# A change to a kernel

A Trainium2 kernel in raw Bass. Each change is traced through the code before it is run; then its result is given, and at the end why.

## The inputs

The reference program's inputs, by name, type and shape:

~~~text
x: float32 [4, 256, 256]
ctx_512: float32 [4, 256, 64]
g_xattn: float32 [2]
g_ffn: float32 [2]
L0_xattn_Wq: float32 [64, 64]
L0_xattn_Wk: float32 [64, 64]
L0_xattn_gamma_raw: float32 []
L0_ffn_gate_w: float32 [64, 256]
L0_ffn_w13: float32 [64, 256, 256]
L0_ffn_w2: float32 [64, 256, 128]
L1_xattn_Wq: float32 [256, 256]
L1_xattn_Wkv_expand: float32 [512, 64]
L1_xattn_Wout: float32 [256, 256]
L1_ffn_gate_w: float32 [8, 256]
L1_ffn_w_gate: float32 [8, 128, 256]
L1_ffn_w_up: float32 [8, 128, 256]
L1_ffn_w_down: float32 [8, 256, 128]
L1_ffn_sh_gate: float32 [256, 256]
L1_ffn_sh_up: float32 [256, 256]
L1_ffn_sh_down: float32 [256, 256]
L1_ffn_se_gate_w: float32 [1, 256]
~~~

## The kernel

This version passes the check below. Parts that the changes do not touch are left out, as marked.

~~~python
from contextlib import ExitStack
import concourse.bass as bass
from concourse import mybir
F32 = mybir.dt.float32
BF16 = mybir.dt.bfloat16
I32 = mybir.dt.int32
F32R = mybir.dt.float32r
ACT = mybir.ActivationFunctionType
ALU = mybir.AluOpType
AX = mybir.AxisListType
ds = bass.ds
P = 128
B, N, D = 4, 256, 256
DC = 64
T = B * N
TT = T // P
BT = N // P
KC = D // P
E0, TOP0 = 64, 8
# ... lines 20 to 23 left out
SKIP = 65536.0
# ... lines 25 to 27 left out
KTH = int(N * 0.3)
ROUNDS = (KTH + 7) // 8
NH, HD = 16, 16
HP = 32
HG, GH = NH * HP // P, P // HP
HS = 64
UNITS = NH * HS // P
E1 = 8
NF = E1 + 2
EPS = 1e-5
RSQRT_GUESS = float(0x5F3759DF)
# ... lines 39 to 44 stand in the diff
    def __init__(self, eng, sem):
        self.eng, self.sem, self.n = eng, sem, 0
    def done(self, ins):
        self.n += 1
        ins.then_inc(self.sem, 1)
    def wait(self, behind=0):
        self.eng.wait_ge(self.sem, self.n - behind)
    def end(self):
        self.wait()
        self.eng.sem_clear(self.sem)
        self.n = 0
def gated_block(nc, xs, ys, x, ctxT, raw, wqk0, gate0, wexp, wq1, wk1, wv1, wo1, gate1, wgu1, wd1, spread, cf, cb, out):
    with ExitStack() as ctx:
        def sb(name, shape, dt=F32):
            return ctx.enter_context(nc.sbuf_tensor(name, shape, dt))
        def sem(name):
            return ctx.enter_context(nc.semaphore(name))
        X = sb("X", [P, TT, D])
        CT = sb("CT", [DC, T])
        WQK0 = sb("WQK0", [DC, 2, P])
        GATE0 = sb("GATE0", [P, KC, E0])
# ... lines 66 to 77 left out
        CF = sb("CF", [P, P + NH + BT * E0])
        ident, sel_head = CF[:, 0:P], CF[:, P:P + NH]
        slot_base = CF[:, P + NH:].rearrange("p (t e) -> p t e", t=BT)
        CB = sb("CB", [P, 5, P], BF16)
        identb, mask_qk, mask_kq, before, onesb = (CB[:, i, :] for i in range(5))
        RAW = sb("RAW", [P, 5])
        SC = sb("SC", [P, 8])
        X1 = sb("X1", [P, TT, D])
        MOE = sb("MOE", [P, TT, D])
        K8 = sb("K8", [P, TT, TOP0])
        IDX = sb("IDX", [P, TT, TOP0], I32)
        W8 = sb("W8", [P, TT, TOP0])
        with ExitStack() as early:
            def sb_early(name, shape):
                return early.enter_context(nc.sbuf_tensor(name, shape, F32))
            XNT = sb_early("XNT", [P, KC, T])
            XNA = sb_early("XNA", [P, TT, D])
            C0 = sb_early("C0", [P, TT, E0])
            KEY = sb_early("KEY", [P, TT, E0])
            C0M = sb_early("C0M", [P, TT, E0])
            C0X = sb_early("C0X", [P, TT, E0])
# ... lines 99 to 114 left out
        SIM = sb("SIM", [P, BT, N])
        TH = sb("TH", [P, BT, N])
        WORK = sb("WORK", [P, BT, N])
        TOP = sb("TOP", [P, BT, 8])
        AM = sb("AM", [P, BT, N])
        BASE = sb("BASE", [P, BT, N])
        XW = sb("XW", [P, BT, D])
        XN = sb("XN", [P, BT, D])
        ST = sb("ST", [P, BT, 6])
        MV = sb("MV", [P, BT, 2])
        RS = sb("RS", [P, BT, 8])
        STX = sb("STX", [P, TT, 6])
# ... lines 127 to 150 stand in the diff
        XF = X[:, :, :].rearrange("p t d -> p (t d)")
        OS = XF[:, 0:HG * N].rearrange("p (g n) -> p g n", g=HG)
        ONT = XF[:, HG * N:HG * N + BT * D].rearrange("p (t d) -> p t d", t=BT)
        ON = XF[:, HG * N + BT * D:].rearrange("p (k n) -> p k n", k=KC)
        VA = sb("VA", [P, BT, NH, HP])
        NM = sb("NM", [P, BT, NH])
# ... lines 157 to 167 left out
        PS = ctx.enter_context(nc.psum_tensor("PS", [P, 8, 512], F32))
# ... lines 169 to 171 left out
        psQK = PS[:, 0, :].rearrange("p (a n) -> p a n", a=2)
        psS = PS[:, 1, :].rearrange("p (a n) -> p a n", a=2)
        psT = PS[:, 2, :].rearrange("p (a n) -> p a n", a=2)
        psX = PS[:, 3, :].rearrange("p (a n) -> p a n", a=2)
        psL = PS[:, 4, 0:BT * E0].rearrange("p (a n) -> p a n", a=BT)
        psR = PS[:, 5, 0:BT * E0].rearrange("p (a n) -> p a n", a=BT)
        psN = PS[:, 6, 0:E0]
# ... lines 179 to 187 left out
        ps2 = PS[:, 0:3, :]
        psO = PS[:, 3:5, :].rearrange("p b (g n) -> p (b g) n", g=2)
        psOT = PS[:, 0:2, :].rearrange("p t (h c) -> p t h c", h=NH)
        psNT = PS[:, 2, :].rearrange("p (a n) -> p a n", a=2)
        psY = psV = psX2 = psX3 = PS[:, 4, :].rearrange("p (a n) -> p a n", a=2)
        psG = PS[:, 4, 0:BT * (E1 + 1)].rearrange("p (a n) -> p a n", a=BT)
# ... lines 194 to 203 stand in the diff
            e_gu e_silu e_h e_down e_acc e_out dve_l1 pool_set stored""".split()
        S = {n: sem(n) for n in names}
        w_loaded = [sem(f"w_loaded{i}") for i in range(2)]
        wr_loaded = [sem(f"wr_loaded{i}") for i in range(RING)]
        xe_loaded = [sem(f"xe_loaded{i}") for i in range(XRING)]
        oe_stored = [sem(f"oe_stored{i}") for i in range(3)]
        gathered = [sem(f"gathered{i}") for i in range(BT)]
        def expert_steps(eng, step, first, last):
            for e in first:
                step(0, e)
            with eng.Fori(0, (E0 - 4) // RING) as turn:
# ... lines 215 to 224 left out
        def _(sp):
            sp.dma_start(RAW[:, :], raw.to_broadcast([P, 5])).then_inc(S["loaded_raw"], 16)
            sp.dma_start(CT[:, :], ctxT).then_inc(S["loaded_ctx"], 16)
            sp.dma_start(WQK0[:, :, :], wqk0).then_inc(S["loaded_ctx"], 16)
            sp.dma_start(X[:, :, :], x.rearrange("(t p) d -> p t d", p=P)).then_inc(S["loaded_x"], 16)
            sp.dma_start(CF[:, :], cf).then_inc(S["loaded_gate0"], 16)
            sp.dma_start(GATE0[:, :, :], gate0).then_inc(S["loaded_gate0"], 16)
            sp.dma_start(CB[:, :, :], cb).then_inc(S["loaded_gate0"], 16)
            sp.wait_ge(S["zero_set"], 1)
            for i in range(SLOTS // (8 * P)):
                sp.dma_start(xs[i * 8 * P:(i + 1) * 8 * P, :].rearrange("(p r) d -> p (r d)", p=P), ZERO)\
                  .then_inc(S["zeroed"], 16)
            for dst, src in ((WQ1[:, :, :, :], wq1), (WK1[:, :, :], wk1), (WV1[:, :], wv1), (WO1[:, :, :], wo1),
                             (GATE1[:, :, :], gate1), (SPREADB[:, :, :, :], spread), (WGU1[:, :, :, :, :], wgu1), (WD1[:, :, :], wd1)):
                sp.dma_start(dst, src).then_inc(S["loaded_l1"], 16)
            for i in range(RING):
                sp.dma_start(WR[:, i, :], wexp[i * P:(i + 1) * P, :]).then_inc(wr_loaded[i], 16)
            def load_slots(turn, place):
                e = turn * RING + place
                sp.dma_start(XE[:, place % XRING, :, :], xs[ds(e * CAP, CAP), :].rearrange("(p r) d -> p r d", r=2))\
                  .then_inc(xe_loaded[place % XRING], 16)
            sp.wait_ge(S["scattered"], 16 * TT * TOP0)
            for e in range(XRING):
                load_slots(0, e)
            def step(turn, place):
# ... lines 250 to 254 left out
                if not fixed or 0 <= e - 2 < E0 - RING:
                    sp.wait_ge(S["oe_done"], e - 1)
                    sp.dma_start(WR[:, (place - 2) % RING, :], wexp[ds((e + (RING - 2)) * P, P), :])\
# ... lines 258 to 260 left out
            with sp.Fori(0, 4) as turn:
# ... lines 262 to 268 left out
            sp.wait_ge(S["flag_ready"], 1)
            with sp.If(sp.value_load(FLAG[0:1, 0:1])):
# ... lines 271 to 273 left out
                with sp.Fori(1, E0 // 2) as i:
                    for s in range(2):
                        sp.wait_ge(S["o_done"], (i * 2 + s - 1) * TT)
                        sp.dma_start(WE[:, s, :], wexp[ds(i * (2 * P) + s * P, P), :]).then_inc(w_loaded[s], 16)
            with sp.Fori(0, B) as b:
                sp.wait_ge(S["e_out"], b + 1)
                sp.dma_start(out[ds(b * N, N), :].rearrange("(t p) d -> p t d", p=P), OUT[:, :, :]).then_inc(S["stored"], 16)
# ... lines 281 to 298 stand in the diff
            pool.wait_ge(S["pool_set"], 5)
            nc.gpsimd.tensor_copy(CTB[:, :], CT[:, 0:N]).then_inc(S["e_ctx"], 1)
            pool.wait_ge(S["all_stored"], 1)
            pool.wait_ge(S["general_done"], 1)
            def gather(t):
                for j in range(TOP0):
                    pool.indirect_dma_start(out=GB[:, t % BT, j, :], out_offset=None, in_=ys,
                                            in_offset=bass.IndirectOffsetOnAxis(ap=IDX[:, t, j:j + 1], axis=0),
                                            bounds_check=SLOTS - 1, oob_is_err=False).then_inc(gathered[t % BT], 16)
            for b in range(B):
# ... lines 309 to 312 left out
                if b:
                    pool.wait_ge(S["e_v"], b)
                    nc.gpsimd.tensor_copy(CTB[:, :], CT[:, b * N:(b + 1) * N]).then_inc(S["e_ctx"], 1)
        @block.tensor
        def _(pe):
            mm = nc.tensor.matmul
            pe.wait_ge(S["loaded_ctx"], 32)
# ... lines 320 to 326 stand in the diff
                for t in range(BT):
# ... lines 328 to 366 stand in the diff
                if reused(turn, place, 2):
                    pe.wait_ge(S["xt_copied"], e - 1)
                for k in range(KC):
                    for r in range(2):
                        last = nc.tensor.transpose(psXE[place % 2][:, k, r * SP_:(r + 1) * SP_],
                                                   XE[:, place % XRING, r, k * P:(k + 1) * P], ident[0:SP_, 0:SP_])
                last.then_inc(S["xt_flipped"], 1)
            def gate_up(turn, place):
# ... lines 375 to 380 left out
                for a in range(2):
                    for k in range(KC):
                        last = mm(psGE[place % 2][:, a, :], W13[:, k, a, :], XTE[:, place % 2, k, :], start=(k == 0), stop=(k == KC - 1))
                last.then_inc(S["gue_done"], 1)
            def down_slots(turn, place):
# ... lines 386 to 389 left out
                for r in range(2):
                    last = mm(psOE[place % 2][:, r, :], HE[:, place % 2, r * SP_:(r + 1) * SP_], WR[:, place % RING, 2 * D:3 * D],
# ... lines 392 to 402 left out
            def all_tokens():
                with pe.Fori(0, E0 // 2) as i:
                    for s in range(2):
# ... lines 406 to 408 left out
                        for q in range(2):
                            pe.wait_ge(S["h_done"], (i * 2 + s) * 2 + q)
                            for a in range(2):
                                for k in range(KC):
                                    last = mm(PS[:, a, :], W13[:, k, a, :], XNT[:, k, q * 512:(q + 1) * 512],
# ... lines 414 to 416 left out
                            for t in range(4):
                                n = q * 4 + t
                                if n < 4:
                                    pe.wait_ge(S["o_used"], (i * 2 + s) * TT + (n + 1) - 1)
                                else:
                                    pe.wait_ge(S["o_used"], (i * 2 + s) * TT + n - 3)
                                mm(PS[:, 4 + t, 0:D], HH[:, q, t * P:(t + 1) * P], W2,
                                   start=True, stop=True).then_inc(S["o_done"], 1)
            pe.wait_ge(S["flag_ready"], 1)
# ... lines 426 to 431 left out
            def spread(dst, part, which):
                for g in range(UNITS):
                    for i in range(2):
                        last = mm(dst[:, g, :], SPREAD[:, which + i, g % (UNITS // KC), :], part[:, i, g // (UNITS // KC), :],
                                  start=(i == 0), stop=(i == 1))
                return last
            def keys(b):
                pe.wait_ge(S["e_ctx"], b + 1)
                for m in range(KC):
                    last = mm(psKc[:, m, :], WK1[:, m, :], CTB[:, :], start=True, stop=True)
# ... lines 442 to 470 left out
            def turn(b, f, ahead):
# ... lines 472 to 507 left out
                for t in range(BT):
                    last = nc.tensor.transpose(psM[:, t * P:(t + 1) * P],
                                               NMP[:, t, :, :].rearrange("p a h -> p (a h)").bitcast(F32), ident)
# ... lines 511 to 513 left out
                def average(g):
                    pe.wait_ge(S["e_exp"], b * NH + (g + 1) * GH)
                    for c in range(BT):
                        for j in range(GH):
                            last = mm(psO[j * HP:(j + 1) * HP, g, c * P:N], VA[:, c, g * GH + j, :],
                                      PP[:, g % 2 * GH + j, c * N:N + c * P], start=(c == 0), stop=(c == BT - 1))
                    last.then_inc(S["e_av"], 1)
                for h in range(NH):
# ... lines 522 to 524 left out
                    mm(dst[:, 0:N], KS[:, u, 0:P], QS[:, u, j, :], start=True, stop=False)
                    mm(dst[:, 0:N], SEL[:, h, :], MT[:, :], start=False, stop=False)
                    mm(dst[:, 0:P], identb, mask_kq, start=False, stop=True)
                    mm(dst[:, N:N + P], KS[:, u, P:N], QS[:, u, j, P:N], start=True, stop=False)
                    mm(dst[:, N:N + P], SEL[:, h, :], MT[:, P:N], start=False, stop=False)
                    mm(dst[:, N:N + P], identb, mask_kq, start=False, stop=True).then_inc(S["e_s2"], 1)
# ... lines 531 to 535 left out
                for t in range(BT):
                    for g in range(HG):
                        last = nc.tensor.transpose(PS[:, t, g * P:(g + 1) * P], OS[:, g, t * P:(t + 1) * P], ident)
# ... lines 539 to 541 left out
                for k in range(KC):
                    for t in range(BT):
                        last = nc.tensor.transpose(psNT[:, k, t * P:(t + 1) * P], ONT[:, t, k * P:(k + 1) * P], ident)
# ... lines 545 to 548 left out
                for t in range(BT):
                    for k in range(KC):
                        last = mm(psY[:, t, :], ON[:, k, t * P:(t + 1) * P], WO1[:, k, :], start=(k == 0), stop=(k == KC - 1))
                last.then_inc(S["e_y"], 1)
                if ahead:
                    keys(b + 1)
# ... lines 555 to 559 left out
                for k in range(KC):
                    for t in range(BT):
                        last = nc.tensor.transpose(psX3[:, k, t * P:(t + 1) * P], XN3[:, t, k * P:(k + 1) * P], ident)
                last.then_inc(S["e_flip3"], 1)
                pe.wait_ge(S["e_xt3"], b + 1)
                for t in range(BT):
                    for k in range(KC):
                        last = mm(psG[:, t, :], XB3[:, k * N + t * P:k * N + (t + 1) * P], GATE1[:, k, :], start=(k == 0), stop=(k == KC - 1))
                last.then_inc(S["e_gate"], 1)
            keys(0)
# ... lines 570 to 574 left out
            with pe.Fori(0, B - 2) as f:
                turn(f + 1, f, True)
            turn(B - 1, B - 2, False)
            for c in range(NF):
                chunk(B - 1, c)
            down(B - 1, NF - 1)
        @block.scalar
        def _(act):
            A = nc.scalar
            act.wait_ge(S["loaded_raw"], 16)
            A.activation(SC[:, 0:1], RAW[:, 0:1], ACT.Tanh, scale=0.5).then_inc(S["tanh_done"], 1)
            A.activation(SC[:, 1:5], RAW[:, 1:5], ACT.Tanh).then_inc(S["tanh_done"], 1)
            def scores(b):
# ... lines 588 to 616 stand in the diff
                act.wait_ge(S["xt_flipped"], e + 1)
                if reused(turn, place, 2):
                    act.wait_ge(S["gue_done"], e - 1)
                A.copy(XTE[:, place % 2, :, :], psXE[place % 2]).then_inc(S["xt_copied"], 1)
            def step(turn, place):
                e = turn * RING + place
# ... lines 623 to 627 left out
                A.activation(SGE[:, place % 2, :], psGE[place % 2][:, 0, :], ACT.Silu).then_inc(S["silue_done"], 1)
                if place >= 2:
                    store_slots(turn, place - 2)
            def store_slots(turn, place):
                e = turn * RING + place
                act.wait_ge(S["oe_copied"], e + 1)
                act.dma_start(ys[ds(e * CAP, CAP), :].rearrange("(p r) d -> p r d", r=2), OE[:, place % 3, :, :])\
# ... lines 635 to 639 left out
            def all_tokens():
                with act.Fori(0, E0) as e:
                    for q in range(2):
# ... lines 643 to 645 left out
                        A.activation(SG[:, q, :], PS[:, 0, :], ACT.Silu).then_inc(S["silu_done"], 1)
            act.wait_ge(S["flag_ready"], 1)
# ... lines 648 to 652 left out
            A.copy(WGH[:, :, :, :, :], WGU1[:, :, :, :, :]).then_inc(S["e_wh"], 1)
            A.copy(SPREAD[:, :, :, :], SPREADB[:, :, :, :]).then_inc(S["e_spread"], 1)
            act.wait_ge(S["e_set"], 1)
            def keys_values(b):
                act.wait_ge(S["e_k"], b + 1)
                A.copy(KP[:, 0, :, :], psKc).then_inc(S["e_hi_k"], 1)
                act.wait_ge(S["e_v"], b + 1)
                A.copy(VA[:, :, :, 0:HD], psV.rearrange("p t (h c) -> p t h c", h=NH)).then_inc(S["e_va"], 1)
            def spread_keys(b):
                act.wait_ge(S["e_k_spread"], b + 1)
                A.copy(KS[:, :, :], psK).then_inc(S["e_ks"], 1)
            def chunk(f, c):
# ... lines 665 to 667 left out
                A.activation(SG1[:, c % 2, :], psGU[:, c % 2, 0, :], ACT.Silu).then_inc(S["e_silu"], 1)
            def turn(b, f, ahead):
# ... lines 670 to 674 left out
                A.copy(XB[:, :, :], psX2).then_inc(S["e_xt"], 1)
                A.copy(XR[:, :, :], X2[:, :, :]).then_inc(S["e_xr"], 1)
                fill(1)
                act.wait_ge(S["e_q"], b + 1)
                A.copy(QP[:, 0, :, :], psQc).then_inc(S["e_hi_q"], 1)
                fill(2)
                act.wait_ge(S["e_q_spread"], b + 1)
                for j in range(2):
                    r, g = slice(j * HS, (j + 1) * HS), slice(0, UNITS // 2)
                    A.copy(QS[r, g, j, :], psQ[r, g, :]).then_inc(S["e_qs"], 1)
# ... lines 685 to 687 left out
                A.copy(MT[0:2 * NH, :], psM).then_inc(S["e_mt"], 1)
                fill(7)
                for h in range(NH):
# ... lines 691 to 693 left out
                    A.activation(PP[:, h % (2 * GH), :], ps2[:, h % 3, 0:N + P], ACT.Exp, scale=HEAD_SCALE).then_inc(S["e_exp"], 1)
                act.wait_ge(S["e_av"], (b + 1) * HG)
                A.copy(OS[:, :, :], psO).then_inc(S["e_os"], 1)
# ... lines 697 to 699 left out
                A.copy(ON[:, :, :], psNT).then_inc(S["e_on"], 1)
                if ahead:
# ... lines 702 to 704 left out
                A.copy(XB3[:, :], PS[:, 4, :]).then_inc(S["e_xt3"], 1)
                act.wait_ge(S["e_xt3"], b + 1)
                A.copy(XH.rearrange("p k n -> p (k n)"), XB3[:, :]).then_inc(S["e_xh"], 1)
                act.wait_ge(S["e_gmax"], b + 1)
                for t in range(BT):
                    A.activation(EG[:, t, 0:E1], G14[:, t, 0:E1], ACT.Exp, bias=GS[:, t, 0:1])
                A.activation(EG[:, :, E1:E1 + 1], GS[:, :, 2:3], ACT.Exp, scale=-1.0)
                for t in range(BT):
                    last = A.activation(EG[:, t, E1 + 1:E1 + 2], TP[:, t, 1:2], ACT.Exp, bias=GS[:, t, 0:1])
# ... lines 714 to 717 left out
            with act.Fori(0, B - 2) as f:
                turn(f + 1, f, True)
            turn(B - 1, B - 2, False)
            for c in range(NF):
                chunk(B - 1, c)
        @block.vector
        def _(dve):
            V = nc.vector
            st = Steps(dve, S["dve_scalar"])
            dve.wait_ge(S["tanh_done"], 2)
# ... lines 728 to 740 stand in the diff
                for t in range(tiles):
                    st.done(V.bn_stats(ST[:, t, :], src(t)))
                st.wait()
                for t in range(tiles):
                    st.done(V.bn_aggr(MV[:, t, :], ST[:, t, :]))
                st.wait()
                v, y, h = RS[:, :, 3:4], RS[:, :, 0:1], RS[:, :, 4:5]
                st.done(V.tensor_scalar(v, MV[:, :, 1:2], EPS, None, ALU.add))
                st.wait()
                st.done(V.tensor_scalar(y.bitcast(I32), v.bitcast(I32), -0.5, RSQRT_GUESS, ALU.mult, ALU.add))
                for _ in range(NEWTON):
                    st.wait()
                    st.done(V.scalar_tensor_tensor(h, y, -0.5, y, ALU.mult, ALU.mult))
                    st.wait()
                    st.done(V.tensor_tensor(h, h, v, ALU.mult))
                    st.wait()
                    st.done(V.scalar_tensor_tensor(y, h, 1.5, y, ALU.add, ALU.mult))
                st.wait()
            def norm(st, src, dst):
                norm_stats(st, lambda t: src[:, t, :], ST, MV, RS)
# ... lines 761 to 782 stand in the diff
                        st.done(V.max(TOP[:, t, :], src[:, t, :]))
                    if r < ROUNDS - 1:
# ... lines 785 to 856 stand in the diff
                                        K8[:, t, :].unsqueeze(2).to_broadcast([P, TOP0, E0]), ALU.is_equal))
                st.wait()
                st.done(V.tensor_tensor(EQ[:, :, :], EQ[:, :, :], C0M[:, t:t + 1, :].to_broadcast([P, TOP0, E0]), ALU.mult))
                st.wait()
                st.done(V.tensor_reduce(W8[:, t, :], EQ[:, :, :], AX.X, ALU.add))
            st.end()
# ... lines 863 to 868 left out
            def step(turn, place):
# ... lines 870 to 873 left out
                V.tensor_tensor(HE[:, place % 2, :], SGE[:, place % 2, :], psGE[place % 2][:, 1, :], ALU.mult).then_inc(S["he_done"], 1)
# ... lines 875 to 878 left out
            def all_tokens():
                dve.wait_ge(S["pool_set"], 5)
                with dve.Fori(0, E0) as e:
                    for q in range(2):
                        dve.wait_ge(S["silu_done"], e * 2 + q + 1)
                        if q == 0:
                            dve.wait_ge(S["o_done"], e * TT)
                        V.tensor_tensor(HH[:, q, :], SG[:, q, :], PS[:, 1, :], ALU.mult).then_inc(S["h_done"], 1)
                        for t in range(4):
                            n = q * 4 + t
                            dve.wait_ge(S["o_done"], e * TT + n + 1)
                            V.scalar_tensor_tensor(MOE[:, n, :], PS[:, 4 + t, 0:D], C0X[:, n, ds(e, 1)], MOE[:, n, :],
                                                   ALU.mult, ALU.add).then_inc(S["o_used"], 1)
                dve.wait_ge(S["o_used"], E0 * TT)
# ... lines 893 to 900 left out
            st.done(V.tensor_copy(MT[:, :], ZP[:, 0:1].to_broadcast([P, N])))
            st.done(V.tensor_copy(SEL[:, :, :], sel_head.unsqueeze(2).to_broadcast([P, NH, P])))
            st.end()
            dve.sem_inc(S["e_set"], 1)
            dve.wait_ge(S["e_wh"], 1)
            V.tensor_tensor(WGL[:, :, :, :, :].rearrange("p c k a n -> p (c k a n)"), WGU1[:, :, :, :, :].rearrange("p c k a n -> p (c k a n)"),
                            WGH[:, :, :, :, :].rearrange("p c k a n -> p (c k a n)").bitcast(F32), ALU.subtract).then_inc(S["e_wl"], 1)
            dve.wait_ge(S["e_wl"], 1)
            V.tensor_copy(QS.rearrange("p g j n -> p (g j n)"), ZP[:, 0:1].to_broadcast([P, UNITS * 2 * N])).then_inc(S["e_zeros"], 1)
            dve.wait_ge(S["e_zeros"], 1)
            def combine(st, b, t):
                dve.wait_ge(gathered[t], (b + 1) * (16 * TOP0))
                for j in range(TOP0):
                    if j:
                        st.wait()
                    so_far = X2[:, t, :] if j else MOE[:, ds(b * BT + t, 1), :]
                    ins = V.scalar_tensor_tensor(X2[:, t, :], GB[:, t, j, :], W8[:, ds(b * BT + t, 1), j:j + 1], so_far, ALU.mult, ALU.add)
# ... lines 918 to 921 left out
            def enter(st, b):
                dve.wait_ge(S["gb_used"], b * BT + BT)
                st.done(V.scalar_tensor_tensor(X2[:, :, :], X2[:, :, :], c_ffn0, X1[:, ds(b * BT, BT), :], ALU.mult, ALU.add))
                st.wait()
                norm(st, X2, XN).then_inc(S["e_xn"], 1)
            def split_keys(b):
                dve.wait_ge(S["e_hi_k"], b + 1)
                V.tensor_tensor(KP[:, 1, :, :], psKc, KP[:, 0, :, :].bitcast(F32), ALU.subtract).then_inc(S["e_lo_k"], 1)
            def add_up(f, c):
                dve.wait_ge(S["e_down"], f * NF + c + 1)
                dve.wait_ge(S["e_acc"], f * NF + c)
                for t in range(BT):
                    w = CM[:, t, min(c, E1):min(c, E1) + 1]
                    if c == 0:
                        last = V.tensor_scalar(FA[:, t, :], psW[:, t, :], w, None, ALU.mult)
                    else:
                        last = V.scalar_tensor_tensor(FA[:, t, :], psW[:, t, :], w, FA[:, t, :], ALU.mult, ALU.add)
                last.then_inc(S["e_acc"], 1)
            def chunk(f, c):
# ... lines 941 to 943 left out
                V.tensor_tensor(H1[:, c % 2, :], SG1[:, c % 2, :], psGU[:, c % 2, 1, :], ALU.mult).then_inc(S["e_h"], 1)
                if c:
                    add_up(f, c - 1)
            def leave(f):
# ... lines 948 to 950 left out
                V.scalar_tensor_tensor(OUT[:, :, :], FA[:, :, :], c_ffn1, X3[:, :, :], ALU.mult, ALU.add).then_inc(S["e_out"], 1)
            def gates(st, b):
# ... lines 953 to 962 left out
                V.tensor_scalar(GS[:, :, 1:2], T8[:, :, 0:1], 1.0, None, ALU.mult).then_inc(S["e_gmax"], 1)
# ... lines 964 to 978 left out
            def turn(st, b, f, ahead):
# ... lines 980 to 987 left out
                V.tensor_tensor(QP[:, 1, :, :], psQc, QP[:, 0, :, :].bitcast(F32), ALU.subtract).then_inc(S["e_lo_q"], 1)
# ... lines 989 to 1005 left out
                V.tensor_tensor(NMP[:, :, 1, :], NM[:, :, :], NMP[:, :, 0, :].bitcast(F32), ALU.subtract).then_inc(S["e_nm"], 1)
# ... lines 1007 to 1017 left out
                for t in range(BT):
                    V.tensor_tensor(ONT[:, t, :].rearrange("p (h c) -> p h c", h=NH), psOT[:, t, :, 0:HD],
                                    RD[:, t, :].unsqueeze(2).to_broadcast([P, NH, HD]), ALU.mult).then_inc(S["e_ont"], 1)
# ... lines 1021 to 1025 left out
                V.scalar_tensor_tensor(X3[:, :, :], psY, c_att1, XR[:, :, :], ALU.mult, ALU.add).then_inc(S["e_x3"], 1)
# ... lines 1027 to 1029 left out
                norm(st, X3, XN3).then_inc(S["e_xn3"], 1)
                dve.wait_ge(S["e_xh"], b + 1)
                V.tensor_tensor(XL.rearrange("p k n -> p (k n)"), XB3[:, :], XH.rearrange("p k n -> p (k n)").bitcast(F32),
                                ALU.subtract).then_inc(S["e_xl"], 1)
# ... lines 1034 to 1117 left out
~~~

## The check

Each version is built for the chip and then run in the instruction-level simulator with its race detector on. The run must end, and the outputs must be finite and agree with the reference within bounds. A version can fail by a data race, a semaphore race, a deadlock, NaN or inf, wrong values, a read of memory that it has not written, or a refusal by the build. The simulator fills memory that was never written with NaN and refuses most reads of bytes that still belong to an earlier tile. The race detector takes semaphore waits and drains, with what follows from them, as order. Queue order serves between TensorE's matmuls and transposes, except in the row-tile case below; on another engine it does not order a compute instruction's write after an earlier compute instruction's read, whatever the distance. It also counts as data races, when nothing orders them, two engines on one PSUM bank and 32-partition quadrant, reads included; two matmuls from different row tiles of one tiling mode into one bank and quadrant; and two Pool instructions in which different Q7 cores both read or both write the same 16 partitions, the cores being counted from each operand's start partition. A wait on an engine's compute instruction covers its earlier compute instructions. Most reads of SBUF or PSUM bytes last written under another tensor's name are refused, padding included.

## Change 1, to the kernel above

~~~diff
--- before.py
+++ after.py
@@ -39,6 +39,7 @@
 NEWTON = 3
 NORM_STEPS = 2 * BT + 2 + 3 * NEWTON
 LOWEST = -3.0e38
+POW_AT = 2
 SIM_SCALE = 1.0 / 16.0
 HEAD_SCALE = HD ** -0.5
 class Steps:
@@ -127,24 +128,22 @@
         MVX = sb("MVX", [P, TT, 2])
         RSX = sb("RSX", [P, TT, 8])
         XB = sb("XB", [P, KC, N])
-        LG = sb("LG", [P, BT, E0])
+        MINUS_HALF = sb("MINUS_HALF", [P, TT])
         LR = sb("LR", [P, BT, E0])
-        MB = sb("MB", [P, BT, E0], BF16)
-        MA = sb("MA", [P, E0], BF16)
+        MB = sb("MB", [P, TT, E0], BF16)
         OV = sb("OV", [P, BT, E0])
-        K1 = sb("K1", [P, BT, E0])
-        KW = sb("KW", [P, BT, 8])
         FM = sb("FM", [P, 1])
         FLAG = sb("FLAG", [P, 1], I32)
         EQ = sb("EQ", [P, TOP0, E0])
-        EX = sb("EX", [P, BT, E0])
         L8 = sb("L8", [P, BT, 8])
-        SM = sb("SM", [P, BT, 4])
+        SM = sb("SM", [P, TT, 4])
         GB = sb("GB", [P, BT, TOP0, D])
         WE = WR
         ZERO = GB[:, 0, :, :].rearrange("p j d -> p (j d)")
         SG = GB[:, 0, 0:4, :].rearrange("p (q k) n -> p q (k n)", q=2)
         HH = GB[:, 0, 4:8, :].rearrange("p (q k) n -> p q (k n)", q=2)
+        ODD = GB[:, 1, 0:6, :].rearrange("p (s k) n -> p s (k n)", s=3).rearrange("p s (t n) -> p s t n", t=BT)
+        SIMS, THS, BASES = ((first[:, :, :], ODD[:, i, :, :]) for i, first in enumerate((SIM, TH, BASE)))
         CTB = sb("CTB", [DC, N])
         X2, X3, FA, OUT, SG1, H1, XR = BASE, SIM, TH, WORK, AM, XW, QK
         XN3 = EQ.rearrange("p j e -> p (j e)").rearrange("p (t d) -> p t d", t=BT)
@@ -194,10 +193,11 @@
         psGU = PS[:, 5:7, :].rearrange("p s (a n) -> p s a n", a=2)
         psW = PS[:, 7, :].rearrange("p (a n) -> p a n", a=2)
         names = """loaded_ctx loaded_x loaded_raw loaded_gate0 loaded_l1 tanh_done scalars_done
-            projected qk_copied scores_done sim_copied th_ready masked flipped xn_ready xn_flipped
+            projected qk_copied scores_done sim_copied th_ready masked summed xn_ready xn_flipped
             xnt_copied logits_done max_ready exp_done dve_scalar dve_mix act_mix x1_kept
+            stats_ready rs_ready coef_ready base_ready var_ready rsx_ready half_set eps_added
             gu_done silu_done h_done o_done o_used
-            zero_set zeroed mask_ready ranked xna_ready idx_ready scattered counted flag_ready w8_ready
+            zero_set zeroed mask_ready ranked idx_ready scattered counted flag_ready w8_ready
             all_stored general_done gb_used xt_flipped xt_copied gue_done silue_done he_done oe_done oe_copied dve_w8
             e_ctx e_spread e_wh e_wl e_zeros e_xh e_xl e_va e_xr e_x3 e_xn e_flip e_xt e_k e_v e_q e_hi_k e_hi_q e_lo_k e_lo_q e_k_spread e_q_spread e_ks e_qs e_s1 e_max e_nm e_flipmax e_mt
             e_set e_s2 e_exp e_av e_os e_ot e_ont e_nt e_on e_y e_xn3 e_flip3 e_xt3 e_gate e_gmax e_gexp
@@ -281,18 +281,32 @@
             sp.wait_ge(S["stored"], 16 * B)
         @block.gpsimd
         def _(pool):
-            nc.gpsimd.memset(GB[:, :, :, :], 0.0).then_inc(S["zero_set"], 1)
+            nc.gpsimd.memset(ZERO, 0.0).then_inc(S["zero_set"], 1)
+            nc.gpsimd.memset(MINUS_HALF[:, :], -0.5).then_inc(S["half_set"], 1)
+            pool.wait_ge(S["half_set"], 1)
+            pool.wait_ge(S["stats_ready"], 1)
+            nc.gpsimd.tensor_scalar(RSX[:, :, 3:4], MVX[:, :, 1:2], EPS, None, ALU.add).then_inc(S["eps_added"], 1)
+            pool.wait_ge(S["eps_added"], 1)
+            nc.gpsimd.tensor_tensor(RSX[:, :, 0:1], RSX[:, :, 3:4], MINUS_HALF[:, :].unsqueeze(2), ALU.pow).then_inc(S["rsx_ready"], 1)
             nc.gpsimd.memset(VA[:, :, :, :], 0.0).then_inc(S["pool_set"], 1)
             pool.wait_ge(S["pool_set"], 1)
             nc.gpsimd.memset(VA[:, :, :, HD:HD + 1], 1.0).then_inc(S["pool_set"], 1)
             nc.gpsimd.memset(MOE[:, :, :], 0.0).then_inc(S["pool_set"], 1)
             nc.gpsimd.memset(G14[:, :, :], 1.0e30).then_inc(S["pool_set"], 1)
             nc.gpsimd.memset(TP[:, :, :], 1.0e30).then_inc(S["pool_set"], 1)
+            def norm_scale(b):
+                pool.wait_ge(S["var_ready"], b + 1)
+                nc.gpsimd.tensor_scalar(RS[:, :, 3:4], MV[:, :, 1:2], EPS, None, ALU.add).then_inc(S["eps_added"], 1)
+                pool.wait_ge(S["eps_added"], b + 2)
+                nc.gpsimd.tensor_tensor(RS[:, :, 0:1], RS[:, :, 3:4], MINUS_HALF[:, 0:BT].unsqueeze(2), ALU.pow).then_inc(S["rs_ready"], 1)
+            norm_scale(0)
             pool.wait_ge(S["zeroed"], 16 * (SLOTS // (8 * P)))
             for t in range(TT):
-                pool.wait_ge(S["xna_ready"], t // BT + 1)
+                pool.wait_ge(S["xn_ready"], t // BT + 1)
                 pool.wait_ge(S["idx_ready"], t // BT + 1)
                 for j in range(TOP0):
+                    if t % BT == BT - 1 and j == POW_AT and t // BT + 1 < B:
+                        norm_scale(t // BT + 1)
                     pool.indirect_dma_start(out=xs, out_offset=bass.IndirectOffsetOnAxis(ap=IDX[:, t, j:j + 1], axis=0),
                                             in_=XNA[:, t, :], in_offset=None, bounds_check=SLOTS - 1, oob_is_err=False)\
                         .then_inc(S["scattered"], 16)
@@ -320,7 +334,7 @@
             def scores(b):
                 pe.wait_ge(S["qk_copied"], b)
                 for a in range(2):
-                    last = mm(psQK[:, a, :], WQK0[:, a, :], CT[:, ds(b * N, N)], start=True, stop=True)
+                    last = mm(psQK[:, a, :], WQK0[:, a, :], CT[:, b * N:(b + 1) * N], start=True, stop=True)
                 last.then_inc(S["projected"], 1)
                 pe.wait_ge(S["qk_copied"], b + 1)
                 pe.wait_ge(S["sim_copied"], b)
@@ -328,39 +342,51 @@
                     last = mm(psS[:, t, :], QK[:, 0, t * P:(t + 1) * P], QK[:, 1, :], start=True, stop=True)
                 last.then_inc(S["scores_done"], 1)
             def mix(b):
-                pe.wait_ge(S["masked"], b + 1)
-                for t in range(BT):
+                pe.wait_ge(S["base_ready"], b + 1)
+                pe.wait_ge(S["x1_kept"], b)
+                for t in range(BT):
+                    mm(psT[:, t, :], ident, BASES[b % 2][:, t, :], start=True, stop=False)
+                    if t == 0:
+                        pe.wait_ge(S["masked"], b + 1)
+                    mm(psT[:, t, :], ident, AM[:, t, :], start=False, stop=False)
                     for c in range(BT):
-                        last = nc.tensor.transpose(psT[:, t, c * P:(c + 1) * P], AM[:, c, t * P:(t + 1) * P], ident)
-                last.then_inc(S["flipped"], 1)
-            def route(b):
+                        last = mm(psT[:, t, c * P:(c + 1) * P], AM[:, c, t * P:(t + 1) * P], ident, start=False, stop=(c == BT - 1))
+                last.then_inc(S["summed"], 1)
+            def logits(b):
                 pe.wait_ge(S["xn_ready"], b + 1)
+                pe.wait_ge(S["xnt_copied"], b)
                 for k in range(KC):
                     for t in range(BT):
-                        last = nc.tensor.transpose(psX[:, k, t * P:(t + 1) * P], XN[:, t, k * P:(k + 1) * P], ident)
+                        last = nc.tensor.transpose(psX[:, k, t * P:(t + 1) * P], XNA[:, b * BT + t, k * P:(k + 1) * P], ident)
                 last.then_inc(S["xn_flipped"], 1)
                 pe.wait_ge(S["xnt_copied"], b + 1)
+                pe.wait_ge(S["mask_ready"], b)
+                pe.wait_ge(S["exp_done"], b)
                 for t in range(BT):
                     for k in range(KC):
-                        last = mm(psL[:, t, :], XB[:, k, t * P:(t + 1) * P], GATE0[:, k, :], start=(k == 0), stop=(k == KC - 1))
+                        last = mm(psL[:, t, :], XNT[:, k, (b * BT + t) * P:(b * BT + t + 1) * P], GATE0[:, k, :], start=(k == 0), stop=(k == KC - 1))
                 last.then_inc(S["logits_done"], 1)
+            def ranks(b):
                 pe.wait_ge(S["mask_ready"], b + 1)
-                for t in range(BT):
-                    mm(psR[:, t, :], before, MB[:, t, :], start=True, stop=False)
-                    if t:
-                        mm(psR[:, t, :], onesb, MB[:, 0, :], start=False, stop=False)
-                    last = mm(psR[:, t, :], onesb, MA[:, :], start=False, stop=True)
+                pe.wait_ge(S["idx_ready"], b)
+                for t in range(BT):
+                    n = b * BT + t
+                    for m in range(n):
+                        mm(psR[:, t, :], onesb, MB[:, m, :], start=(m == 0), stop=False)
+                    last = mm(psR[:, t, :], before, MB[:, n, :], start=(n == 0), stop=True)
                 last.then_inc(S["ranked"], 1)
             scores(0)
+            scores(1)
             pe.wait_ge(S["loaded_gate0"], 48)
-            with pe.Fori(0, B - 1) as b:
+            for b in range(B):
                 mix(b)
-                scores(b + 1)
-                route(b)
-            mix(B - 1)
-            route(B - 1)
-            pe.wait_ge(S["idx_ready"], B)
-            mm(psN, onesb, MA[:, :], start=True, stop=True).then_inc(S["counted"], 1)
+                logits(b)
+                ranks(b)
+                if b + 2 < B:
+                    scores(b + 2)
+            for n in range(TT):
+                last = mm(psN, onesb, MB[:, n, :], start=(n == 0), stop=(n == TT - 1))
+            last.then_inc(S["counted"], 1)
             def flip(turn, place):
                 e = turn * RING + place
                 pe.wait_ge(xe_loaded[place % XRING], uses(turn, place, XRING) * 16 + 16)
@@ -588,29 +614,39 @@
                 act.wait_ge(S["projected"], b + 1)
                 A.copy(QK[:, :, :], psQK).then_inc(S["qk_copied"], 1)
                 act.wait_ge(S["scores_done"], b + 1)
-                act.wait_ge(S["masked"], b)
-                A.mul(SIM[:, :, :], psS, SIM_SCALE).then_inc(S["sim_copied"], 1)
+                if b >= 2:
+                    act.wait_ge(S["masked"], b - 1)
+                A.mul(SIMS[b % 2], psS, SIM_SCALE).then_inc(S["sim_copied"], 1)
                 act.wait_ge(S["sim_copied"], b + 1)
-                A.activation(TH[:, :, :], SIM[:, :, :], ACT.Tanh, scale=0.5).then_inc(S["act_mix"], 1)
+                A.activation(THS[b % 2], SIMS[b % 2], ACT.Tanh, scale=0.5).then_inc(S["act_mix"], 1)
                 act.wait_ge(S["act_mix"], b + 1)
-                A.add(TH[:, :, :], TH[:, :, :], 1.0).then_inc(S["th_ready"], 1)
-            def route(b):
-                act.wait_ge(S["xn_ready"], b + 1)
-                A.copy(X1[:, ds(b * BT, BT), :], XW[:, :, :])
-                A.copy(XNA[:, ds(b * BT, BT), :], XN[:, :, :]).then_inc(S["xna_ready"], 1)
+                act.wait_ge(S["scalars_done"], 1)
+                A.activation(THS[b % 2], THS[b % 2], ACT.Identity, scale=SC[:, 5:6], bias=SC[:, 5:6]).then_inc(S["th_ready"], 1)
+            def base(b):
+                act.wait_ge(S["coef_ready"], 1)
+                if b >= 2:
+                    act.wait_ge(S["summed"], b - 1)
+                for t in range(BT):
+                    n = b * BT + t
+                    last = A.activation(BASES[b % 2][:, t, :], X[:, n, :], ACT.Identity, scale=RSX[:, n, 1:2], bias=RSX[:, n, 2:3])
+                last.then_inc(S["base_ready"], 1)
+            scores(0)
+            scores(1)
+            base(0)
+            base(1)
+            for b in range(B):
+                act.wait_ge(S["summed"], b + 1)
+                A.copy(X1[:, b * BT:(b + 1) * BT, :], psT).then_inc(S["x1_kept"], 1)
                 act.wait_ge(S["xn_flipped"], b + 1)
-                A.copy(XNT[:, :, ds(b * N, N)], psX)
-                act.wait_ge(S["logits_done"], b)
-                A.copy(XB[:, :, :], psX).then_inc(S["xnt_copied"], 1)
-                act.wait_ge(S["max_ready"], b + 1)
-                for t in range(BT):
-                    last = A.activation(EX[:, t, :], LG[:, t, :], ACT.Exp, bias=SM[:, t, 0:1], accum_out=SM[:, t, 1:2])
+                A.copy(XNT[:, :, b * N:(b + 1) * N], psX).then_inc(S["xnt_copied"], 1)
+                act.wait_ge(S["mask_ready"], b + 1)
+                for t in range(BT):
+                    n = b * BT + t
+                    last = A.activation(C0[:, n, :], psL[:, t, :], ACT.Exp, bias=SM[:, n, 0:1], accum_out=SM[:, n, 1:2])
                 last.then_inc(S["exp_done"], 1)
-            scores(0)
-            with act.Fori(0, B - 1) as b:
-                scores(b + 1)
-                route(b)
-            route(B - 1)
+                if b + 2 < B:
+                    scores(b + 2)
+                    base(b + 2)
             A.preload_act_table(ACT.Silu)
             def copy_flipped(turn, place):
                 e = turn * RING + place
@@ -728,13 +764,11 @@
             st.done(V.tensor_scalar(SC[:, 5:6], SC[:, 0:1], 1.0, 0.125, ALU.add, ALU.mult))
             st.done(V.tensor_scalar(SC[:, 6:7], SC[:, 0:1], -0.5, 0.5, ALU.mult, ALU.add))
             st.wait()
-            st.done(V.tensor_tensor(SC[:, 5:6], SC[:, 5:6], SC[:, 1:2], ALU.mult))
             st.done(V.tensor_tensor(SC[:, 6:7], SC[:, 6:7], SC[:, 1:2], ALU.mult))
-            st.wait()
-            st.done(V.memset(MA[:, :], 0.0))
+            V.tensor_tensor(SC[:, 5:6], SC[:, 5:6], SC[:, 1:2], ALU.mult).then_inc(S["scalars_done"], 1)
             st.wait()
             st.end()
-            c_graph, c_norm = SC[:, 5:6], SC[:, 6:7]
+            c_norm = SC[:, 6:7]
             c_ffn0, c_att1, c_ffn1 = SC[:, 3:4], SC[:, 2:3], SC[:, 4:5]
             def norm_stats(st, src, ST, MV, RS):
                 tiles = ST.shape[1]
@@ -761,22 +795,10 @@
                 for t in range(BT):
                     last = V.tensor_scalar(dst[:, t, :], src[:, t, :], MV[:, t, 0:1], RS[:, t, 0:1], ALU.subtract, ALU.mult)
                 return last
-            dve.wait_ge(S["loaded_x"], 16)
             st = Steps(dve, S["dve_mix"])
-            norm_stats(st, lambda t: X[:, t, :], STX, MVX, RSX)
-            st.done(V.tensor_scalar(RSX[:, :, 1:2], RSX[:, :, 0:1], c_norm, None, ALU.mult))
-            st.wait()
-            st.done(V.scalar_tensor_tensor(RSX[:, :, 2:3], MVX[:, :, 0:1], -1.0, RSX[:, :, 1:2], ALU.mult, ALU.mult))
-            st.wait()
-            st.done(V.tensor_scalar(RSX[:, :, 1:2], RSX[:, :, 1:2], 1.0, None, ALU.add))
-            st.wait()
-            def threshold(b):
-                dve.wait_ge(S["sim_copied"], b + 1)
-                for t in range(BT):
-                    st.done(V.tensor_scalar(BASE[:, t, :], X[:, ds(b * BT + t, 1), :], RSX[:, ds(b * BT + t, 1), 1:2],
-                                            RSX[:, ds(b * BT + t, 1), 2:3], ALU.mult, ALU.add))
-                for r in range(ROUNDS):
-                    src = SIM if r == 0 else WORK
+            def top_rounds(b, first, last):
+                for r in range(first, last):
+                    src = SIMS[b % 2] if r == 0 else WORK
                     for t in range(BT):
                         if r:
                             st.wait(1)
@@ -785,72 +807,117 @@
                         for t in range(BT):
                             st.wait(1)
                             st.done(V.match_replace(WORK[:, t, :], TOP[:, t, :], src[:, t, :], LOWEST))
-                st.wait()
-            def mix(b):
+            def coefficients():
+                dve.wait_ge(S["loaded_x"], 16)
+                for t in range(TT):
+                    st.done(V.bn_stats(STX[:, t, :], X[:, t, :]))
+                st.wait()
+                for t in range(TT):
+                    last = V.bn_aggr(MVX[:, t, :], STX[:, t, :])
+                    if t < TT - 1:
+                        st.done(last)
+                last.then_inc(S["stats_ready"], 1)
+            def base_scale():
+                dve.wait_ge(S["stats_ready"], 1)
+                dve.wait_ge(S["rsx_ready"], 1)
+                st.done(V.tensor_scalar(RSX[:, :, 1:2], RSX[:, :, 0:1], c_norm, None, ALU.mult))
+                st.wait()
+                st.done(V.scalar_tensor_tensor(RSX[:, :, 2:3], MVX[:, :, 0:1], -1.0, RSX[:, :, 1:2], ALU.mult, ALU.mult))
+                st.wait()
+                V.tensor_scalar(RSX[:, :, 1:2], RSX[:, :, 1:2], 1.0, None, ALU.add).then_inc(S["coef_ready"], 1)
+            def mask(b):
                 k = (KTH - 1) % 8
                 dve.wait_ge(S["th_ready"], b + 1)
-                for t in range(BT):
-                    last = V.scalar_tensor_tensor(AM[:, t, :], SIM[:, t, :], TOP[:, t, k:k + 1], TH[:, t, :], ALU.is_ge, ALU.mult)
+                dve.wait_ge(S["summed"], b)
+                st.wait()
+                for t in range(BT):
+                    last = V.scalar_tensor_tensor(AM[:, t, :], SIMS[b % 2][:, t, :], TOP[:, t, k:k + 1], THS[b % 2][:, t, :], ALU.is_ge, ALU.mult)
+                    if t < BT - 1:
+                        st.done(last)
                 last.then_inc(S["masked"], 1)
                 dve.wait_ge(S["masked"], b + 1)
-                st.done(V.scalar_tensor_tensor(XW[:, :, :], AM[:, :, :], c_graph, BASE[:, :, :], ALU.mult, ALU.add))
-                st.wait()
-                dve.wait_ge(S["flipped"], b + 1)
-                st.done(V.scalar_tensor_tensor(XW[:, :, :], psT, c_graph, XW[:, :, :], ALU.mult, ALU.add))
-                st.wait()
-                norm(st, XW, XN).then_inc(S["xn_ready"], 1)
-            def route(b):
+            def mix_stats(b):
+                dve.wait_ge(S["x1_kept"], b + 1)
+                for t in range(BT):
+                    st.done(V.bn_stats(ST[:, t, :], X1[:, b * BT + t, :]))
+                st.wait()
+                for t in range(BT):
+                    last = V.bn_aggr(MV[:, t, :], ST[:, t, :])
+                    if t < BT - 1:
+                        st.done(last)
+                last.then_inc(S["var_ready"], 1)
+            def mix_norm(b):
+                dve.wait_ge(S["var_ready"], b + 1)
+                dve.wait_ge(S["rs_ready"], b + 1)
+                for t in range(BT):
+                    last = V.tensor_scalar(XNA[:, b * BT + t, :], X1[:, b * BT + t, :], MV[:, t, 0:1], RS[:, t, 0:1], ALU.subtract, ALU.mult)
+                    if t < BT - 1:
+                        st.done(last)
+                last.then_inc(S["xn_ready"], 1)
+            def choose(b):
                 dve.wait_ge(S["logits_done"], b + 1)
-                st.done(V.tensor_copy(LG[:, :, :], psL))
-                st.wait()
-                for t in range(BT):
-                    st.done(V.max(L8[:, t, :], LG[:, t, :]))
-                st.wait()
-                V.tensor_scalar(SM[:, :, 0:1], L8[:, :, 0:1], -1.0, None, ALU.mult).then_inc(S["max_ready"], 1)
-                for t in range(BT):
-                    st.done(V.match_replace(LR[:, t, :], L8[:, t, :], LG[:, t, :], LOWEST))
-                st.wait()
-                V.tensor_tensor(MB[:, :, :], LG[:, :, :], LR[:, :, :], ALU.not_equal).then_inc(S["mask_ready"], 1)
+                for t in range(BT):
+                    st.done(V.max(L8[:, t, :], psL[:, t, :]))
+                st.wait()
+                st.done(V.tensor_scalar(SM[:, b * BT:(b + 1) * BT, 0:1], L8[:, :, 0:1], -1.0, None, ALU.mult))
+                for t in range(BT):
+                    st.done(V.match_replace(LR[:, t, :], L8[:, t, :], psL[:, t, :], LOWEST))
+                st.wait()
+                V.tensor_tensor(MB[:, b * BT:(b + 1) * BT, :], psL, LR[:, :, :], ALU.not_equal).then_inc(S["mask_ready"], 1)
+            def place(b):
+                keys = KEY[:, b * BT:(b + 1) * BT, :]
                 dve.wait_ge(S["mask_ready"], b + 1)
-                dve.wait_ge(S["exp_done"], b + 1)
-                st.done(V.reciprocal(SM[:, :, 2:3], SM[:, :, 1:2]))
-                st.wait()
-                for t in range(BT):
-                    st.done(V.scalar_tensor_tensor(C0[:, ds(b * BT + t, 1), :], EX[:, t, :], SM[:, t, 2:3], MB[:, t, :], ALU.mult, ALU.mult))
                 dve.wait_ge(S["ranked"], b + 1)
                 st.done(V.tensor_scalar(OV[:, :, :], psR, float(CAP), None, ALU.is_ge))
-                st.done(V.tensor_tensor(K1[:, :, :], psR, slot_base, ALU.add))
-                st.done(V.tensor_tensor(MA[:, :], MA[:, :], MB[:, 0, :], ALU.add))
-                st.wait()
-                st.done(V.tensor_tensor(MA[:, :], MA[:, :], MB[:, 1, :], ALU.add))
-                st.done(V.scalar_tensor_tensor(K1[:, :, :], OV[:, :, :], SKIP, K1[:, :, :], ALU.mult, ALU.add))
-                st.done(V.tensor_tensor(C0X[:, ds(b * BT, BT), :], C0[:, ds(b * BT, BT), :], OV[:, :, :], ALU.mult))
-                st.wait()
-                st.done(V.tensor_tensor(K1[:, :, :], K1[:, :, :], MB[:, :, :], ALU.mult))
-                st.done(V.tensor_tensor(C0M[:, ds(b * BT, BT), :], C0[:, ds(b * BT, BT), :], C0X[:, ds(b * BT, BT), :], ALU.subtract))
-                st.wait()
-                for t in range(BT):
-                    st.done(V.max(KW[:, t, :], K1[:, t, :]))
-                st.done(V.tensor_copy(KEY[:, ds(b * BT, BT), :], K1[:, :, :]))
-                st.wait()
-                st.done(V.tensor_copy(K8[:, ds(b * BT, BT), :], KW[:, :, :]))
-                V.tensor_scalar(IDX[:, ds(b * BT, BT), :], KW[:, :, :], -1.0, None, ALU.add).then_inc(S["idx_ready"], 1)
-                st.wait()
-            threshold(0)
-            st.end()
-            with dve.Fori(0, B - 1) as b:
-                mix(b)
-                threshold(b + 1)
-                route(b)
-                st.end()
-            mix(B - 1)
-            route(B - 1)
+                st.done(V.tensor_tensor(keys, psR, slot_base, ALU.add))
+                st.wait()
+                st.done(V.scalar_tensor_tensor(keys, OV[:, :, :], SKIP, keys, ALU.mult, ALU.add))
+                st.wait()
+                st.done(V.tensor_tensor(keys, keys, MB[:, b * BT:(b + 1) * BT, :], ALU.mult))
+                st.wait()
+                for t in range(BT):
+                    st.done(V.max(K8[:, b * BT + t, :], keys[:, t, :]))
+                st.wait()
+                V.tensor_scalar(IDX[:, b * BT:(b + 1) * BT, :], K8[:, b * BT:(b + 1) * BT, :], -1.0, None, ALU.add).then_inc(S["idx_ready"], 1)
+            dve.wait_ge(S["sim_copied"], 1)
+            top_rounds(0, 0, 3)
+            coefficients()
+            top_rounds(0, 3, 6)
+            base_scale()
+            top_rounds(0, 6, ROUNDS)
+            for b in range(B):
+                mask(b)
+                ahead = b + 1 < B
+                if ahead:
+                    dve.wait_ge(S["sim_copied"], b + 2)
+                    top_rounds(b + 1, 0, 2)
+                mix_stats(b)
+                if ahead:
+                    top_rounds(b + 1, 2, 3)
+                mix_norm(b)
+                if ahead:
+                    top_rounds(b + 1, 3, 5)
+                choose(b)
+                if ahead:
+                    top_rounds(b + 1, 5, 6)
+                place(b)
+                if ahead:
+                    top_rounds(b + 1, 6, ROUNDS)
             st.end()
             st = Steps(dve, S["dve_w8"])
             dve.wait_ge(S["counted"], 1)
             st.done(V.tensor_reduce(FM[:, :], psN, AX.X, ALU.max))
             st.wait()
             V.tensor_scalar(FLAG[:, :], FM[:, :], float(CAP), None, ALU.is_gt).then_inc(S["flag_ready"], 1)
+            dve.wait_ge(S["exp_done"], B)
+            st.done(V.reciprocal(SM[:, :, 2:3], SM[:, :, 1:2]))
+            st.done(V.tensor_tensor(C0[:, :, :], C0[:, :, :], MB[:, :, :], ALU.mult))
+            st.wait()
+            st.done(V.tensor_tensor(C0[:, :, :], C0[:, :, :], SM[:, :, 2:3].to_broadcast([P, TT, E0]), ALU.mult))
+            st.wait()
+            st.done(V.scalar_tensor_tensor(C0X[:, :, :], KEY[:, :, :], SKIP, C0[:, :, :], ALU.is_ge, ALU.mult))
+            st.wait()
+            st.done(V.tensor_tensor(C0M[:, :, :], C0[:, :, :], C0X[:, :, :], ALU.subtract))
             for t in range(TT):
                 st.wait()
                 st.done(V.tensor_tensor(EQ[:, :, :], KEY[:, t:t + 1, :].to_broadcast([P, TOP0, E0]),
~~~

### Trace

1. Inventory, hunk by hunk.
   - POW_AT = 2 is added.
   - LG, MA, K1, KW and EX are dropped. MINUS_HALF is added, MB and SM grow to TT, and ODD is carved from GB[:,1,0:6], giving SIMS, THS and BASES.
   - Semaphores flipped and xna_ready go. summed, stats_ready, rs_ready, coef_ready, base_ready, var_ready, rsx_ready, half_set and eps_added come.
   - Pool: the memset shrinks to ZERO, `pow` steps are added, and norm_scale sits inside the scatter.
   - PE: psT (bank 2) becomes a sum of matmuls. psL (4), psR (5) and psN (6) use XNT and MB[TT]. Loops are unrolled.
   - ACT: TH is scaled by SC5, base moves here, X1 is now copied from psT, and Exp now writes into C0.
   - DVE: top rounds are cut into pieces, choose and place are split, and C0 is finished after flag_ready.

2. Space and shapes. Removed: 512+128+512+64+512 = 1728 bytes. Added: 32+768+96 = 896. SBUF shrinks. GB[:,1,0:6,:] is [P,6,256], then [P,3,512], then [P,3,2,256], so each ODD slice matches SIM, TH and BASE. Nine semaphores come and two go.

3. Is anything of GB now read unwritten? `memset(ZERO, 0.0)` covers only GB[:,0]. ODD is written by ACT in scores(1) and base(1). GB[:,1,6:8] has no first writer but the gather. In-bounds gathers write it. An index past SLOTS-1 skips its row, after which W8 = 0 multiplies whatever lies there, NaN included. K8 is sorted downward by `V.max`, so overflowed keys (65536 and up) take j=0 first. Columns 6 and 7 are skipped only when seven or more of a token's eight experts overflow at t=1. Columns 0 to 5 hold finite stale data. This is a residual risk that depends on the inputs, not a certain fault.

4. Mix arithmetic. Formerly XW = BASE + c·AM + c·AMᵀ with AM = mask·(tanh+1). Now TH = c·tanh + c, so AM carries c. psT[t] receives identᵀ·BASE, identᵀ·AM[t], and AM[:,c,t-block]ᵀ·ident for c=0,1. start=True at t=1 clears bank 2's bits, but group t=0 has ended; the PSUM page of the Trainium skill says that only bits are cleared. The result equals the old one. SC5 is read by ACT after `wait_ge(S["scalars_done"], 1)`, which the last SC5 write increments.

5. Do SIMS, THS and BASES survive double use? For b=2, ACT waits masked ≥ 1, so mask(0) and the rounds before it have finished reading slot 0. base(2) waits summed ≥ 1, so mix(0) has read BASES[0]. b=3 is the same with 2. AM: mask(b) waits summed ≥ b. QK: projected b+1 covers PE's earlier score matmuls. All are closed by waits, not by queue order.

6. DVE step counting across the cuts. ROUNDS = 10. Within a round, wait(1) before max t0 leaves only match t1 open; the wait before max t1 leaves only max t0 open. After mix_norm one counted instruction intervenes, so wait(1) covers both matches. Round 0 of b+1 has no wait and writes TOP, which mask(b) read: `dve.wait_ge(S["masked"], b + 1)` closes it. WORK was last read in round 9, and mask's st.wait closes that.

7. MV, ST and RS between DVE and Pool. mix_stats(1) rewrites ST, read by bn_aggr(0), and var_ready 1 was awaited. It rewrites MV, read by mix_norm(0): choose(0) waited logits_done 1, after PE waited xn_ready 1. Pool's RS write in norm_scale(1) waits var_ready 2, which covers mix_norm(0). eps_added: first value 1, norm_scale(0) gives 2 and waits b+2 = 2, norm_scale(3) gives 5 and waits 5. MINUS_HALF is guarded by half_set. All Pool operands are SBUF, [P,TT,1] or [P,BT,1], starting at partition 0. The Trainium skill does not say whether Pool takes `pow`; the op gives (v+eps)^-0.5, the wanted value.

8. PSUM banks between engines.
   - psT: PE waits x1_kept b and ACT waits summed b+1; DVE no longer reads it.
   - psX: PE waits xnt_copied b.
   - psL: DVE reads up to the MB instruction, whose mask_ready releases ACT's Exp. PE's next write waits mask_ready b and exp_done b, so DVE and ACT never read bank 4 together.
   - psR: PE waits idx_ready b, past DVE's OV and keys reads.
   - match_replace and not_equal each take one PSUM tensor; max has a PSUM source. That obeys the single-PSUM-input rule.

9. Can it deadlock? ACT scores(0), scores(1) need only PE and scalars_done. DVE's first rounds need sim_copied 1, then loaded_x. Pool needs stats_ready and gives rsx_ready, DVE gives coef_ready, ACT runs base(0) and base(1), PE runs mix(0). At b=0, DVE's rounds for block 1 need sim_copied 2, already given. PE scores(2) follows ranks(0), and ACT scores(2) follows Exp(0). Both can arrive, with masked ≥ 1 met. Pool's norm_scale(1) is at t=1, j=2, behind idx_ready 1, given by place(0), before mix_norm(1) waits rs_ready 2. norm_scale(3) is at t=5, and t=7 calls none. No cycle.

10. Ranks and counts. For n=0: `before` alone, start and stop. For n=5: five onesb matmuls, start at m=0, then `before`. This equals the old running MA, and psN sums all eight tiles. MB slots are awaited by mask_ready b+1; ranks(3) already awaited all before psN.

11. Weights. ACT writes exp(l−max) to C0 with its sum in SM slot 1. SM slot 0 precedes mask_ready on DVE. After exp_done 4, C0 is multiplied by MB and 1/sum, with st.wait between. C0X = (KEY ≥ 65536)·C0: selected overflow keys carry SKIP, while unselected ones have C0 = 0. C0M is closed by the loop's first st.wait. K8, KEY and IDX are written in slices after waits.

12. Later users. norm() still writes its own RS slots. XN, XB and XW get their first writes in layer 1 (norm, `XB` copy, H1). The gather into GB[:,1] follows all_stored and general_done, after all ODD readers. pool_set still reaches 5. Lines left out might name a removed buffer; none printed does.

13. Weighing. No certain fault was found. The riskiest new access is ODD inside GB[:,1], closed against its slot reuse by masked/summed ≥ b−1 and against the gather by all_stored and general_done. What remains is unset GB[:,1,6:8] under extreme overflow, and Pool `pow`. The forecast is that the version passes.

Verdict before the run: it passes the check (chance of passing: 77 in 100).

### Result

The version passed the check. It also gave the right result on a Trainium2 chip.

## Why change 1 passed

A near version failed with a data race:

~~~text
PsumBankConflict: PSUM bank conflict (core 0): Activation READ(PS) and the earlier DVE READ(PS) both use PSUM bank 2, partitions 0-31, and nothing orders them: the earlier instruction is DVE instruction #73 and engine Activation is only synchronized with DVE instructions through #63.
Prior Instruction I-3885 : DVE BNStats out=[dt.float32@ST_set+6:[[12, 128], [1, 6]]] in=[dt.float32@PS_set+1280:[[4096, 128], [1, 256]]]  update:S[dve_mix]++1
Current Instruction I-3056 : ACT TensorCopy wait:S[summed]>=1 out=[dt.float32@X1_set:[[2048, 128], [1, 512]]] in=[dt.float32@PS_set+1024:[[4096, 128], [1, 512]]]  update:S[x1_kept]++1
~~~

From that version to this one:

~~~diff
--- before.py
+++ after.py
@@ -345,5 +345,4 @@
                 pe.wait_ge(S["base_ready"], b + 1)
                 pe.wait_ge(S["x1_kept"], b)
-                pe.wait_ge(S["xn_ready"], b)
                 for t in range(BT):
                     mm(psT[:, t, :], ident, BASES[b % 2][:, t, :], start=True, stop=False)
@@ -641,5 +640,5 @@
                 act.wait_ge(S["xn_flipped"], b + 1)
                 A.copy(XNT[:, :, b * N:(b + 1) * N], psX).then_inc(S["xnt_copied"], 1)
-                act.wait_ge(S["max_ready"], b + 1)
+                act.wait_ge(S["mask_ready"], b + 1)
                 for t in range(BT):
                     n = b * BT + t
@@ -839,7 +838,7 @@
                 dve.wait_ge(S["masked"], b + 1)
             def mix_stats(b):
-                dve.wait_ge(S["summed"], b + 1)
-                for t in range(BT):
-                    st.done(V.bn_stats(ST[:, t, :], psT[:, t, :]))
+                dve.wait_ge(S["x1_kept"], b + 1)
+                for t in range(BT):
+                    st.done(V.bn_stats(ST[:, t, :], X1[:, b * BT + t, :]))
                 st.wait()
                 for t in range(BT):
@@ -852,5 +851,5 @@
                 dve.wait_ge(S["rs_ready"], b + 1)
                 for t in range(BT):
-                    last = V.tensor_scalar(XNA[:, b * BT + t, :], psT[:, t, :], MV[:, t, 0:1], RS[:, t, 0:1], ALU.subtract, ALU.mult)
+                    last = V.tensor_scalar(XNA[:, b * BT + t, :], X1[:, b * BT + t, :], MV[:, t, 0:1], RS[:, t, 0:1], ALU.subtract, ALU.mult)
                     if t < BT - 1:
                         st.done(last)
@@ -861,5 +860,5 @@
                     st.done(V.max(L8[:, t, :], psL[:, t, :]))
                 st.wait()
-                V.tensor_scalar(SM[:, b * BT:(b + 1) * BT, 0:1], L8[:, :, 0:1], -1.0, None, ALU.mult).then_inc(S["max_ready"], 1)
+                st.done(V.tensor_scalar(SM[:, b * BT:(b + 1) * BT, 0:1], L8[:, :, 0:1], -1.0, None, ALU.mult))
                 for t in range(BT):
                     st.done(V.match_replace(LR[:, t, :], L8[:, t, :], psL[:, t, :], LOWEST))
~~~

The easiest place to break was psT, PSUM bank 2, whose sum must feed both the kept X1 and the statistics. Here only ACT reads it: `act.wait_ge(S["summed"], b + 1)`, then `A.copy(X1[...], psT)` increments `x1_kept`. DVE starts with `dve.wait_ge(S["x1_kept"], b + 1)`, and both `bn_stats` and the normalisation read X1 in SBUF.

In the near version DVE waited for `summed` and read `psT[:, t, :]`, while ACT copied the same bank after the same `summed` value. The message names that pair: BNStats at PS+1280, which is bank 2 (1024) plus 256, so t=1, against the ACT copy at PS+1024. Nothing orders the two reads. The Trainium skill's PSUM page says two engines on one bank and quadrant collide, reads against reads included, so the rule is also the chip's. The near version was not run on a chip.

Bank 4 had the same shape, though the message does not name it. ACT's Exp over psL was released by `max_ready`, ahead of DVE's `match_replace` and `not_equal` reads of psL. Now it waits for `mask_ready`, incremented by the last DVE read. PE's `exp_done` wait before the next logits matmuls keeps DVE's next psL reads behind Exp.

The trace in hindsight. The forecast was right. Step 8 decided it: it gives psT to ACT alone ("DVE no longer reads it") and puts Exp behind `mask_ready`. It did not quote the `x1_kept` wait that orders DVE's X1 reads.

Step 9 is loose in "need sim_copied 2, already given". It holds as an argument about progress, but none of DVE's waits by then, such as `sim_copied` 1 and `th_ready` 1, shows that the value is already there. The value comes, because ACT's scores(1) waits for nothing from DVE's later rounds, so no cycle forms.

The pass settles step 7's doubt on Pool `pow`: it builds and gives right results, on the chip too. Step 3's doubt about GB[:,1,6:8] under heavy overflow is settled for the checked inputs only; other inputs were not run. Step 12 partly rested on left-out lines.

To carry over. When a change gives a PSUM result a second reader on another engine, check per bank and quadrant that one read waits for the other's completion, since waiting for the producing matmul does not order two readers. Copying to SBUF once and letting the second engine wait for that copy closes it.
